# A change to a kernel

A Trainium2 kernel in raw Bass. Each change is traced through the code before it is run; then its result is given, and at the end why.

## The inputs

From the reference program:

~~~python
kernel_name = 'mk_seq_postln_d1_jaxref_r4_55e439'
~~~

The reference program's inputs, by name, type and shape:

~~~text
L0_attn_x: float32 [2, 2048, 256]
L0_attn_Wq: float32 [1024, 256]
L0_attn_Wk: float32 [1024, 256]
L0_attn_Wv: float32 [256, 256]
L0_attn_Wdl: float32 [192, 256]
L0_attn_Wdt: float32 [16, 256]
L0_attn_Wout: float32 [256, 256]
L0_attn_A_log: float32 [16]
L0_attn_dt_bias: float32 [16]
L0_attn_Lp: float32 [16, 12]
L0_attn_ln_g: float32 [256]
L0_attn_ln_b: float32 [256]
L0_ffn_wf: float32 [256, 256]
L0_ffn_uf: float32 [256, 256]
L0_ffn_bf: float32 [256]
L0_ffn_wi: float32 [256, 256]
L0_ffn_ui: float32 [256, 256]
L0_ffn_bi: float32 [256]
L0_ffn_wc: float32 [256, 256]
L0_ffn_uc: float32 [256, 256]
L0_ffn_bc: float32 [256]
L0_ffn_wo: float32 [256, 256]
L0_ffn_uo: float32 [256, 256]
L0_ffn_bo: float32 [256]
L0_ffn_in_c: float32 [256]
~~~

## The kernel

This version passes the check below. Parts that the changes do not touch are left out, as marked.

~~~python
import numpy as np
import concourse.bass as bass
from concourse import mybir
from contextlib import ExitStack
P = 128
F32 = mybir.dt.float32
F32R = mybir.dt.float32r
ALU = mybir.AluOpType
ACT = mybir.ActivationFunctionType
AX = mybir.AxisListType
H = 16
LV = 12
NL = LV + 1
NT = 4096
NC = NT // P
CB = 16
NSG = NC // 2
NG = 4 * NC
# ... lines 19 to 32 left out
STEPS = range(-3, NG + 13)
FIRST_FFN = NG - 1
SPLIT_AT = [NG - 16 + i for i in (0, 1, 2, 3, 4, 5, 6, 8)]
SPLIT = [0, 4, 1, 5, 2, 6, 3, 7]
def token_jobs(s):
    out = []
    for d, j in ((12, 7), (0, 0), (0, 1), (1, 2), (3, 8), (5, 3), (7, 4), (8, 5)):
        if j == 7 and s > NG - 12:
            d = 10
        n = s + 11 - d
        if n % 8 == 0 and (0 if j == 7 else 1) <= n // 8 < NSG:
            out.append((n // 8, j))
    return out
# ... lines 46 to 51 stand in the diff
    return (s - d) // 4 if s >= d and (s - d) % 4 == 0 and (s - d) // 4 < NC else None
def split_x_at(s):
    return (s + 13) // 8 if s % 8 == 3 and 2 <= (s + 13) // 8 < NSG else None
def misc_jobs(s):
# ... lines 56 to 63 stand in the diff
            out += [("state", ci, 0)]
    for sg, j in token_jobs(s):
        if j == 3:
            out += [("cgt", sg, 0)]
        if j == 5:
            out += [("cft", sg, 0)]
    for sg, j in token_jobs(s):
# ... lines 71 to 73 left out
MISC = {}
for _s in range(-4, NG):
    for _job in misc_jobs(_s) if _s > -4 else [("tok", 0, 0), ("tok", 0, 1), ("cgt", 0, 0), ("cft", 0, 0)]:
        MISC[_job] = (len(MISC) % 2, len(MISC) // 2)
INTER = {ci: n for n, ci in enumerate([c for c in range(NC) if c % CB])}
STATE = {ci: n for n, ci in enumerate([c for c in range(NC) if c % CB < CB - 1])}
MERGE = {ci: n for n, ci in enumerate([c for c in STATE if c % 4 == 3])}
def runs(cc):
    out = []
    for l in [l for l in range(4) if cc >> l & 1]:
        if out and out[-1][0] + out[-1][2] == l:
            out[-1][2] += 1
        else:
            out.append([l, bin(cc & (1 << l) - 1).count("1"), 1])
# ... lines 88 to 106 left out
EARLY = {NG - 5: ("t", 0, 0), NG - 4: ("x", 0, 0, 0, 0), NG - 3: ("t", 0, 1)}
FIRST_BIAS = NG - 6
# ... lines 109 to 111 left out
def units_at(s):
    n = s - FIRST_FFN
    if s in EARLY:
        return [EARLY[s]]
    return [] if n < 0 else [u for g in (GROUPS[n:] if s == STEPS[-1] else GROUPS[n:n + 1]) for u in g]
def program(nc, x, xT, wqk, wtok, wout, wffn, cst, bcv, fv, out):
    ctx = ExitStack()
# ... lines 119 to 124 stand in the diff
            return ctx.enter_context(nc.semaphore(name))
        banks = [ctx.enter_context(nc.psum_tensor(f"bank{i}", [P, 512], F32)) for i in range(8)]
        XP, YB, MB = banks[1:5], banks[5], banks[6:8]
        xs = sb("xs", [P, NC, 256])
        wH, wL = [sb(n, [P, 2, 2048], F32R) for n in ("wH", "wL")]
        wtH, wtL = [sb(n, [P, 2, 464], F32R) for n in ("wtH", "wtL")]
        xt = [sb(f"xt{i}", [P, 2, 256]) for i in range(2)]
        wo = sb("wo", [P, 2, 256])
        cs = sb("cs", [P, C_CT])
        bv = sb("bv", [P, B_END])
# ... lines 135 to 142 stand in the diff
        rs1 = sb("rs1", [P, 1])
        st2 = sb("st2", [P, 6])
        mv2 = sb("mv2", [P, 2])
        lr2 = sb("lr2", [P, 1])
        rs2 = sb("rs2", [P, 1])
        b0 = sb("b0", [P, 2, 3])
        c0H, c0L = [sb(n, [P, 2, 2], F32R) for n in ("c0H", "c0L")]
        mv3 = sb("mv3", [P, NC, 2])
        rs3 = sb("rs3", [P, NC])
        lr3 = sb("lr3", [P, NC])
        nm3 = sb("nm3", [P, NC])
        nb3 = sb("nb3", [P, NC])
# ... lines 155 to 175 left out
        KT = [KT0, sb1("KT1", [P, 8, 256])]
        Kt = sb1("Kt", [P, 1024])
        cB = [sb1(f"cB{i}", [P, 4, 2, 128]) for i in range(2)]
        zt = sb1("zt", [P, 4, 256])
        S = sb1("S", [P, 4, 4, 48])
# ... lines 181 to 183 left out
        W = sb1("W", [P, H, 128])
        zs = [sb1(f"zs{i}", [P, 256]) for i in range(2)]
        first.close()
        yT = [sb(f"yT{t}", [P, 2, 512]) for t in range(2)]
        ys = [[[sb(f"{n}{t}{i}", [P, 2, 512], F32R) for t in range(2)] for n in ("yH", "yL")] for i in range(2)]
        yH, yL = [[[ys[i][n][t] for i in range(2)] for t in range(2)] for n in range(2)]
        gb = [[sb(f"g{i}{n}", [P, 512]) for n in range(3)] for i in range(2)]
        c1 = [sb(f"c1{i}", [P, 2, 512]) for i in range(2)]
        c1H, c1L, c2H, c2L = [[sb(f"{n}{i}", [P, 2, 512], F32R) for i in range(2)] for n in ("c1H", "c1L", "c2H", "c2L")]
        cu = [sb(f"cu{i}", [P, 256]) for i in range(2)]
        hh = [sb(f"hh{i}", [P, 512]) for i in range(2)]
        st3 = sb("st3", [P, 4, 6])
        ident = cs[:, C_ID:C_ID + 128]
        c0 = fvs[:, 6:8]
        ring = [banks[0:3], [banks[3], banks[6], banks[7]]]
        wt0 = W[:, :, :].rearrange("p h t -> p (h t)")[:, 0:928].rearrange("p (k n) -> p k n", k=2)
        w0 = [t[:, :, :].rearrange("p m t -> p (m t)") for t in (QT[1], KT[1])]
        def kt(ap):
            return ap.rearrange("(k p) n -> p k n", p=P)
        xv = x.rearrange("(n p) d -> p n d", p=P)
        ov = out.rearrange("(t n p) d -> p t n d", t=2, p=P)
        l_wt, l_cst, l_wo, l_out, l_c = sem("l_wt"), sem("l_cst"), sem("l_wo"), sem("l_out"), sem("l_c")
        l_bv, l_b2 = sem("l_bv"), sem("l_b2")
# ... lines 207 to 216 stand in the diff
        a_wh, a_xh, a_ea, a_qk = sem("a_wh"), sem("a_xh"), sem("a_ea"), sem("a_qk")
        a_u, a_l1, a_lw, a_ln = sem("a_u"), sem("a_l1"), sem("a_lw"), sem("a_ln")
        a_dv, a_dec, a_coef = sem("a_dv"), sem("a_dec"), sem("a_coef")
        a_e = sem("a_e")
        a_wf, a_c0, a_yh, a_g = sem("a_wf"), sem("a_c0"), sem("a_yh"), sem("a_g")
        a_c1, a_c2, a_hh, a_nb, a_out = sem("a_c1"), sem("a_c2"), sem("a_hh"), sem("a_nb"), sem("a_out")
        d_own, d_wl, d_pre, d_abs = sem("d_own"), sem("d_wl"), sem("d_pre"), sem("d_abs")
        d_lp = sem("d_lp")
        d_gg, d_tm, d_ll = sem("d_gg"), sem("d_tm"), sem("d_ll")
        d_red, d_ct = sem("d_red"), sem("d_ct")
        d_w, d_yt, d_S = sem("d_w"), sem("d_yt"), sem("d_S")
# ... lines 228 to 234 stand in the diff
        g_wf, g_c0, g_c1l, g_c2l, g_hh, g_rs3 = [sem(n) for n in ("g_wf", "g_c0", "g_c1l", "g_c2l", "g_hh", "g_rs3")]
        m_free = [sem("m_free0"), sem("m_free1")]
        def wcol(n, mt=None):
            return slice(256 * n + 128 * mt, 256 * n + 128 * mt + 128) if mt is not None else slice(256 * n, 256 * n + 256)
        block = ctx.enter_context(nc.Block())
        @block.sync
        def _(e):
            def load_x(sg):
                e.dma_start(xs[:, 2 * sg:2 * sg + 2, :], xv[:, 2 * sg:2 * sg + 2, :]).then_inc(l_x[sg], 16)
            def load_xt(sg):
                e.dma_start(xt[sg % 2][:, :, :], kt(xT)[:, :, 256 * sg:256 * sg + 256]).then_inc(l_xt[sg % 2], 16)
            def load_wf(i):
                if i < 2:
                    e.wait_ge(g_xl, NSG - 2 + i)
# ... lines 249 to 252 left out
            def load_coefs(sg):
                m, u = MISC["cft", sg, 0]
                e.wait_ge(m_free[m], u + 1)
                e.dma_start(scr.rearrange("a l c t -> (a l) (c t)"), cT[:, :]).then_inc(l_sc, 16)
                e.wait_ge(l_sc, 16 * sg + 16)
                for c in range(2):
                    ci = 2 * sg + c
                    if ci in INTER:
                        if ci >= 2 and ci - 2 in INTER:
                            for h in range(2):
                                m, u = MISC["inter", ci - 2, h]
                                e.wait_ge(m_free[m], u + 1)
                        for a in range(8):
                            e.dma_start(cB[c][16 * a:16 * a + 16, :, :, :].rearrange("p l u t -> p (l u) t"),
# ... lines 267 to 278 stand in the diff
                    e.wait_ge(g_yl, t + 1)
                else:
                    e.wait_ge(d_yl, TURN[blk - 1, t] - 1)
                s4 = xscr[4 * c0:4 * c0 + 16, :, :].rearrange("g f (k j t) -> j f k g t", k=2, j=4)
                for j in range(4):
                    for k in range(2):
                        e.dma_start(yT[t][32 * j:32 * j + 32, k, :].rearrange("f (g t) -> f g t", g=16),
                                    s4[j, :, k, :, :]).then_inc(l_yT[t], 16)
# ... lines 287 to 308 left out
            for s in STEPS:
                for i in [i for i in range(8) if s == (NG - 20 if i < 2 else NG - 17 + i)]:
                    load_wf(i)
                for sg, j in token_jobs(s):
                    if j == 5:
                        load_coefs(sg)
                        if sg + 2 < NSG:
                            load_x(sg + 2)
                if (sg := split_x_at(s)) is not None and sg + 2 < NSG:
                    e.wait_ge(g_xl, sg)
                    load_xt(sg + 2)
                if s in (NG - 8, NG - 7):
# ... lines 321 to 326 stand in the diff
            for n in range(16):
                if n == 2:
                    for t in range(2):
                        load_turned(3, t)
                e.wait_ge(a_out, n + 1)
                if n == 15:
                    e.wait_ge(d_out, 1)
                e.dma_start(ov[:, :, n, :], xs[:, n:n + 17:16, :]).then_inc(l_out, 16)
# ... lines 335 to 337 left out
        def wf_landed(n):
            return 16 * (NSG // 2 + n // 2 + 1)
        @block.tensor
        def _(e):
            def mm(o, a, b, start=True, stop=True):
                return e.matmul(o, a, b, start=start, stop=stop)
            def tr(o, i):
                return e.transpose(o, i, ident)
# ... lines 346 to 349 left out
            def exponents(ci):
# ... lines 351 to 355 left out
                e.wait_ge(a_qk, min(4 * ci + 9, 8 * NSG))
# ... lines 357 to 362 left out
                m.then_inc(p_x, 1)
            def scores(ci, u):
                c, b = ci % 2, (ci // 2) % 2
                e.wait_ge(a_e, 4 * ci + 2 * u + 2)
                for n in range(8):
                    r, j, q = 64 * (n % 2), n // 2, 4 * u + n // 2
                    m = mm(XP[2 * u + n % 2][:, 128 * j:128 * j + 128], KT[b][r:r + 64, q, 128 * c:128 * c + 128],
                           QT[b][r:r + 64, q, 128 * c:128 * c + 128])
                m.then_inc(p_sc, 1)
            def weigh(ci, u):
                sg, c = ci // 2, ci % 2
                e.wait_ge(d_w, 4 * ci + 2 * u + 2)
                if u == 0:
                    m, n = MISC["tok", sg, c]
                    e.wait_ge(m_free[m], n + 1)
                    if ci:
                        e.wait_ge(d_oo, ci)
                    if ci == 0:
                        e.wait_ge(g_v0, 3)
                for k in range(2):
                    for n in range(4):
                        h = 8 * k + 4 * u + n
                        v = 192 * k + 48 * n + 16 * u
                        y = e.matmul(YB[32 * n:32 * n + 32, 128 * k:128 * k + 128], V[sg % 3][:, c, v:v + 32],
# ... lines 387 to 403 stand in the diff
                    e.wait_ge(d_S, MERGE[ci - 1] + 1)
                else:
                    m, u = MISC["state", ci - 1, 0]
                    e.wait_ge(m_free[m], u + 1)
                for k in range(2):
                    m, u = MISC["inter", ci, k]
                    e.wait_ge(m_free[m], u)
                for l, i, w in runs(cc):
                    for i in range(i, i + w):
                        for o in range(2):
                            for n in range(4):
                                for k in range(2):
                                    r = slice(64 * k, 64 * k + 64)
                                    t = e.matmul(MB[MISC["inter", ci, k][0]][32 * n:32 * n + 32, 128 * i:128 * i + 128],
# ... lines 418 to 422 left out
            def turn_coefs(sg):
                m, u = MISC["cft", sg, 0]
                e.wait_ge(a_coef, sg + 1)
                e.wait_ge(m_free[m], u)
                for c in range(2):
                    t = tr(MB[m][0:64, 128 * c:128 * c + 128], cf[:, c, :])
                t.then_inc(p_cf, 1)
            def state(ci):
# ... lines 431 to 440 stand in the diff
                        k = 64 * h
                        t = e.matmul(MB[m][k:k + 64, 16 * q:16 * q + 16], Kt[:, 128 * q + k:128 * q + k + 64],
                                     Vw[b][:, c, 128 * h + 16 * q:128 * h + 16 * q + 16], start=True, stop=True,
                                     tile_position=(0, k))
                t.then_inc(p_st, 1)
            def out_proj(ci):
                e.wait_ge(d_yt, ci + 1)
# ... lines 448 to 452 left out
            def decays(sg):
                m, u = MISC["cgt", sg, 0]
                e.wait_ge(d_gg, sg + 1)
                e.wait_ge(m_free[m], u)
                g2 = ng[:, :, 0, 0:H]
                mm(MB[m][:, 0:32], cs[:, C_TRI:C_TRI + 128], g2)
                mm(MB[m][:, 32:64], cs[:, C_ONE:C_ONE + 128], g2)
                for c in range(2):
                    t = mm(MB[m][:, 64 + 128 * c:192 + 128 * c], ng[:, c, :, :].rearrange("p q h -> p (q h)"),
                           cs[:, C_TRI:C_TRI + 128])
                t.then_inc(p_cg, 1)
            def first_tokens():
                e.wait_ge(l_xt[0], 16)
                e.wait_ge(d_lp, 1)
                for c in range(2):
                    m, u = MISC["tok", 0, c]
                    for k in range(2):
                        y = mm(MB[m][:, 0:464], xt[0][:, k, 128 * c:128 * c + 128], wt0[:, k, :], k == 0, k == 1)
                    y.then_inc(p_tok, 1)
            def first_project(j):
# ... lines 473 to 478 left out
                if j >= 2:
                    e.wait_ge(a_qk, j - 1)
# ... lines 481 to 485 left out
            def tokens(sg):
# ... lines 487 to 490 left out
                for c in range(2):
                    m, u = MISC["tok", sg, c]
                    if u:
                        e.wait_ge(m_free[m], u)
                    t = slice(128 * c, 128 * c + 128)
                    for k in range(2):
                        y = mm3(MB[m][:, 0:464], xH[b][:, k, t], xL[b][:, k, t], wtH[:, k, :], wtL[:, k, :], k == 0, k == 1)
                    y.then_inc(p_tok, 1)
            def project(sg, j):
# ... lines 500 to 507 left out
                if not project_bank(j):
                    e.wait_ge(a_qk, 8 * sg + (j - 1 if j % 4 == 1 else j))
# ... lines 510 to 517 left out
            def first_bias():
                e.wait_ge(a_qk, 8 * NSG)
# ... lines 520 to 528 left out
            def gate_x(blk, t, mt, n):
# ... lines 530 to 534 left out
                elif idx == 0 and n == 1:
                    e.wait_ge(d_w, 4 * NC)
                if n == 0:
                    if blk:
                        e.wait_ge(d_yl, TURN[blk, t] - 1)
                    else:
                        e.wait_ge(g_yl, t + 1)
                if idx == 1 and n:
                    e.wait_ge(m_free[n - 1], len([m for m, u in MISC.values() if m == n - 1]))
# ... lines 544 to 570 left out
            def outputs(n):
# ... lines 572 to 579 left out
                else:
                    e.wait_ge(d_oo, NC)
# ... lines 582 to 604 left out
                first_project(j)
            turn_coefs(0)
            for s in STEPS:
                ci, n = s // 4, s % 4
                if 0 <= ci < NC and n == 0:
                    exponents(ci)
                if (c1 := chunk_at(s, 4)) is not None:
# ... lines 612 to 619 stand in the diff
                        if ci in INTER:
                            inter(ci)
                if (c1 := chunk_at(s, 6)) is not None:
                    out_proj(c1)
                for sg, j in token_jobs(s):
                    if j == 3:
                        decays(sg)
                for sg, j in project_jobs(s):
                    project(sg, j)
                if n == 3 and ci in STATE:
# ... lines 630 to 648 left out
        def _(e):
            def act(o, i, f, **kw):
                return e.activation(o, i, f, **kw)
            def split_x(sg):
# ... lines 653 to 656 left out
                act(xH[i][:, :, :], xt[sg % 2][:, :, :], ACT.Copy).then_inc(a_xh, 1)
            def split_wq(i):
                e.wait_ge(l_wq[i], 32)
                c = slice(512 * i, 512 * i + 512)
                for k in range(2):
                    act(wH[:, k, c], w0[k][:, c], ACT.Copy).then_inc(a_wh, 1)
            def project(sg, j):
                n = 5 * (j % 2) if sg == 0 else project_bank(j)
                b, q = sg % 2, j % 2 == 0
                m0 = j if q else 8 + j - 1
                src = banks[n][:, :].rearrange("p (m t) -> p m t", m=2)
                e.wait_ge(p_proj, 8 * sg + j + 1)
                if sg == 1 and j == 0:
                    e.wait_ge(d_wl, 5)
# ... lines 671 to 676 stand in the diff
                    act(KT[b][:, m0 - 8:m0 - 6, :], src, ACT.Copy).then_inc(a_qk, 1)
            def tokens(sg, j):
                b = sg % 2
                if j == 0:
                    for c in range(2):
                        m, u = MISC["tok", sg, c]
                        e.wait_ge(d_pre, 2 * sg + c + 1)
                        if sg < 3 and c == 0:
                            e.wait_ge(g_v0, sg + 1)
                        if sg >= 3 and c == 0:
                            e.wait_ge(p_y, 4 * (sg - 3) + 4)
                        for u in range(2):
                            v = act(V[sg % 3][:, c, 192 * u:192 * u + 192].rearrange("p (n o d) -> p o n d", n=4, o=3)[:, 0:3:2],
                                    MB[m][:, 128 * u:128 * u + 128].rearrange("p (o n d) -> p o n d", o=2, n=4), ACT.Copy)
                        v.then_inc(m_free[m], 1)
# ... lines 692 to 701 left out
                if j == 4:
                    e.wait_ge(d_ll, sg + 1)
                    if sg >= 2:
                        m, u = MISC["state", max(c for c in STATE if c < 2 * sg - 2), 0]
                        e.wait_ge(m_free[m], u + 1)
# ... lines 707 to 721 left out
            def turn_coefs(sg):
                m, u = MISC["cft", sg, 0]
                e.wait_ge(p_cf, sg + 1)
                if sg >= 1:
                    e.wait_ge(l_sc, 16 * sg)
                act(cT[:, :], MB[m][0:64, 0:256], ACT.Copy).then_inc(m_free[m], 1)
            def exps(ci):
                e.wait_ge(p_x, ci + 1)
                if ci:
# ... lines 731 to 743 stand in the diff
                act(wH[:, :, wcol(SPLIT[i])], xt[i % 2][:, :, :], ACT.Copy).then_inc(a_wf, 1)
            def turn_block(blk, t):
                i = blk % 2
# ... lines 747 to 753 stand in the diff
                    act(yH[t][i][:, k, :], yT[t][:, k, :], ACT.Copy).then_inc(a_yh, 1)
            def gate(blk, t, mt, n):
                y, idx = blk % 2, 4 * blk + 2 * t + mt
                e.wait_ge(p_gate, 3 * idx + n + 1)
                if n == 0:
                    if idx == 0:
                        e.wait_ge(d_b0, 1)
# ... lines 761 to 772 left out
                if t == 0:
# ... lines 774 to 776 left out
                    act(c1H[y][:, mt, :], c1[y][:, mt, :], ACT.Copy).then_inc(a_c1, 1)
                else:
# ... lines 779 to 781 left out
                    act(c2H[y][:, mt, :], gb[mt][1][:, :], ACT.Copy).then_inc(a_c2, 1)
            def gate_h(h, n):
# ... lines 784 to 789 left out
                if n == 2:
                    e.wait_ge(d_c2, 8 + h)
                    act(c2H[1][:, 1, r], gb[1][1][:, r], ACT.Copy).then_inc(a_c2, 1)
# ... lines 793 to 796 left out
            def out_norm(n):
                e.wait_ge(g_rs3, n + 1)
                act(nb3[:, n:n + 17:16], nm3[:, n:n + 17:16], ACT.Copy, scale=-1.0).then_inc(a_nb, 1)
                e.wait_ge(a_nb, n + 1)
                for c in (n, n + 16) if n < 15 else (n,):
                    a = act(xs[:, c, :], xs[:, c, :], ACT.Identity, scale=rs3[:, c:c + 1], bias=nb3[:, c:c + 1])
# ... lines 803 to 807 left out
            act(wtH[:, :, :], wt0, ACT.Copy).then_inc(a_wh, 1)
# ... lines 809 to 825 left out
            turn_coefs(0)
            for s in STEPS:
                if 0 <= s < NG and s % 4 == 0:
                    exps(s // 4)
                if s == 0:
                    tokens(1, 1)
                if (sg := split_x_at(s)) is not None:
# ... lines 833 to 840 stand in the diff
                    if j == 5:
                        turn_coefs(sg)
                if s == -1:
                    tokens(1, 0)
                for sg, j in token_jobs(s):
                    if (sg, j) not in ((1, 0), (1, 1)):
                        tokens(sg, j)
# ... lines 848 to 864 left out
        def _(e):
            made = 0
            summed = {}
            def tt(o, a, b, op):
                return e.tensor_tensor(o, a, b, op)
            def stt(o, a, s, b, op0, op1):
                return e.scalar_tensor_tensor(out=o, in0=a, scalar=s, in1=b, op0=op0, op1=op1)
            def split_wq(i, n):
                c = slice(512 * i, 512 * i + 512)
                for k in range(2):
                    e.wait_ge(a_wh, 2 + 2 * n + k)
                    tt(wL[:, k, c], w0[k][:, c], wH[:, k, c], ALU.subtract).then_inc(d_wl, 1)
            def softplus(sg):
                nonlocal made
                e.wait_ge(a_lw, sg + 1)
                for a in (1.0, -1.0):
                    e.tensor_scalar(t1[:, :, :], (t2 if a > 0 else t1)[:, :, :], a, None, ALU.add).then_inc(d_own, 1)
                    made += 1
                    e.wait_ge(d_own, made)
                tt(t1[:, :, :], t1[:, :, :], t2[:, :, :], ALU.subtract).then_inc(d_own, 1)
                made += 1
                e.wait_ge(d_own, made)
                tt(t4[:, :, :], t4[:, :, :], t1[:, :, :], ALU.mult).then_inc(d_own, 1)
                made += 1
                e.wait_ge(d_own, made)
                tt(t3[:, :, :], t3[:, :, :], t4[:, :, :], ALU.subtract).then_inc(d_own, 1)
                made += 1
                e.wait_ge(d_own, made)
# ... lines 893 to 898 stand in the diff
                    hs = slice(8 * k + 4 * u, 8 * k + 4 * u + 4)
                    tt(W[:, hs, :], XP[2 * u + k][:, :].rearrange("p (h t) -> p h t", h=4), E[:, hs, :],
                       ALU.mult).then_inc(d_w, 1)
            def inter(ci):
                nonlocal made
                cc, c = ci % CB, ci % 2
                n = bin(cc).count("1")
                e.wait_ge(p_in, INTER[ci] + 1)
                e.wait_ge(l_cB[c], 128 * len([i for i in INTER if i <= ci and i % 2 == c]))
                for k in range(2):
                    m, u = MISC["inter", ci, k]
                    for l, i, w in runs(cc):
                        src = MB[m][:, 128 * i:128 * i + 128 * w].rearrange("p (l t) -> p l t", l=w)
# ... lines 912 to 915 left out
                        z = tt(o, src, cB[c][:, l:l + w, k, :], ALU.mult)
                    z.then_inc(m_free[m], 1)
                for k in range(2):
                    m, u = MISC["inter", ci, k]
                    e.wait_ge(m_free[m], u + 1)
                if n == 4:
                    tt(zt[:, 0:2, :], zt[:, 0:2, :], zt[:, 2:4, :], ALU.add).then_inc(d_own, 1)
                if n == 3:
                    tt(zt[:, 0, :], zt[:, 0, :], zt[:, 2, :], ALU.add).then_inc(d_own, 1)
# ... lines 925 to 927 left out
                if n > 1:
                    tt(zs[ci % 2][:, :], zt[:, 0, :], zt[:, 1, :], ALU.add).then_inc(d_own, 1)
                    made += 1
                summed[ci] = made
            def turn_y(ci):
                e.wait_ge(p_y, 2 * ci + 2)
                if ci:
                    e.wait_ge(p_op, ci)
                if ci in INTER:
                    e.wait_ge(d_own, summed[ci])
                    tt(yt[:, :], YB[:, 0:256], zs[ci % 2][:, :], ALU.add).then_inc(d_yt, 1)
                else:
                    e.tensor_copy(yt[:, :], YB[:, 0:256]).then_inc(d_yt, 1)
            def state(ci):
                nonlocal made
                cc, sg, c, b = ci % CB, ci // 2, ci % 2, (ci // 2) % 2
                nb, z = cc.bit_length(), ((cc + 1) & -(cc + 1)).bit_length() - 1
                def part(l):
                    return S[:, l, :, :].rearrange("p n (o d) -> p o n d", o=3)[:, 0:3:2]
                m, u = MISC["state", ci, 0]
# ... lines 948 to 952 left out
                if nb:
                    for o in range(2):
                        s4 = S[:, 0:nb, :, 32 * o:32 * o + 16]
                        tt(s4, s4, bc(dec[b][:, c, 4 * o:4 * o + 4], 1, nb).unsqueeze(3).broadcast_to([P, nb, 4, 16]),
                           ALU.mult).then_inc(d_own, 1)
                        made += 1
                    e.wait_ge(d_own, made)
                e.wait_ge(p_st, STATE[ci] + 1)
                src = MB[m][:, 0:128].rearrange("p (o n d) -> p o n d", o=2, n=4)
                if z == 0:
                    e.tensor_copy(part(0), src).then_inc(m_free[m], 1)
                else:
                    tt(part(z), src, part(0), ALU.add).then_inc(m_free[m], 1)
                for l in range(1, z):
                    if l == 1:
                        e.wait_ge(m_free[m], u + 1)
                    last = l == z - 1
                    tt(S[:, z, :, :], S[:, z, :, :], S[:, l, :, :], ALU.add).then_inc(d_S if last else d_own, 1)
# ... lines 971 to 975 left out
                else:
                    e.wait_ge(m_free[m], u + 1)
            def out_proj(ci):
# ... lines 979 to 982 left out
                tt(oo[:, :], YB[:, 256:512], xs[:, ci, :], ALU.add).then_inc(d_oo, 1)
                e.wait_ge(d_oo, ci + 1)
                e.bn_stats(st1[:, :], oo[:, :]).then_inc(d_own, 1)
# ... lines 986 to 988 left out
            def normalise(ci):
                nonlocal made
                e.wait_ge(g_rs1, ci + 1)
                if ci:
                    e.wait_ge(g_x1, ci)
                else:
                    e.wait_ge(l_b2, 32)
                stt(oo[:, :], oo[:, :], mv1[:, 0:1], bv[:, B_G:B_G + 256], ALU.subtract, ALU.mult).then_inc(d_own, 1)
                made += 1
                e.wait_ge(d_own, made)
                stt(oo[:, :], oo[:, :], rs1[:, 0:1], bv[:, B_B:B_B + 256], ALU.mult, ALU.add).then_inc(d_nn, 1)
# ... lines 1000 to 1017 stand in the diff
                if j == 0:
                    for c in range(2):
                        m, u = MISC["tok", sg, c]
                        e.wait_ge(p_tok, 2 * sg + c + 1)
                        tt(pre[:, c, :], MB[m][:, 256:464], bv[:, B_BI:B_BI + 208], ALU.add).then_inc(d_pre, 1)
                if j == 1:
                    e.wait_ge(d_pre, 2 * sg + 2)
                    stt(t1[:, :, :], pre[:, :, :], -1.0, pre[:, :, :], ALU.mult, ALU.max).then_inc(d_abs, 1)
                if j == 2 and sg == 1:
                    softplus(1)
                if j == 8:
                    if sg > 1:
                        e.wait_ge(g_sp, sg - 1)
                    stt(t3[:, :, :], pre[:, :, :], 0.0, t3[:, :, :], ALU.max, ALU.add).then_inc(d_own, 1)
# ... lines 1032 to 1037 left out
                    tt(ng[:, :, :, 0:H], bc(sp4[:, :, :, LV], 2, 4), eA[:, :].unsqueeze(1).unsqueeze(1).broadcast_to([P, 2, 4, H]),
                       ALU.mult).then_inc(d_gg, 1)
                    e.tensor_scalar(t1[:, :, :], t3[:, :, :], TINY, None, ALU.max).then_inc(d_tm, 1)
                    e.tensor_scalar(t4[:, :, :], pre[:, :, :], LN2_64, 0.0, ALU.add, ALU.min).then_inc(d_own, 1)
                    made += 1
                if j == 3:
                    m, u = MISC["cgt", sg, 0]
# ... lines 1045 to 1048 left out
                    e.tensor_copy(cgt[:, :], MB[m][:, 0:320]).then_inc(m_free[m], 1)
                if j == 4:
                    m, u = MISC["cgt", sg, 0]
                    cg = cgt[:, 0:32].rearrange("p (c h) -> p c h", c=2)
                    tot = cgt[:, 32:64].rearrange("p (c h) -> p c h", c=2)
                    e.wait_ge(m_free[m], u + 1)
# ... lines 1055 to 1058 left out
                    tt(dcol[:, :, :], cg, tot, ALU.subtract).then_inc(d_own, 1)
                    made += 1
                    tt(t2[:, :, :], t2[:, :, :], t4[:, :, :], ALU.add).then_inc(d_own, 1)
# ... lines 1062 to 1064 left out
                    tt(ll[:, :, :].rearrange("p c (h l) -> p (c h) l", l=NL), t2v, bc(cgt[:, 0:32], 2, NL),
                       ALU.subtract).then_inc(d_ll, 1)
            def turn_levels(ci):
# ... lines 1068 to 1076 left out
                if ci >= 2:
                    e.wait_ge(p_x, ci - 1)
                e.wait_ge(d_own, made)
                e.transpose(CT[c][:, :], C[:, :, :].rearrange("p h l -> p (h l)")).then_inc(d_ct, 1)
            def first_bias():
                e.wait_ge(p_b0, 1)
                tt(b0[:, :, :].rearrange("p m n -> p (m n)"),
                   banks[0][:, 0:12].rearrange("p (n t) -> p n t", t=2)[:, :, 0], fvs[:, 0:6], ALU.add).then_inc(d_b0, 1)
            def turn_block(blk, t):
                i = blk % 2
                for k in range(2):
                    e.wait_ge(a_yh, 2 * TURN[blk, t] + k + 1)
                    y = tt(yL[t][i][:, k, :], yT[t][:, k, :], yH[t][i][:, k, :], ALU.subtract)
                y.then_inc(d_yl, 1)
            def cells(blk, t, mt):
# ... lines 1092 to 1094 left out
                tt(gb[i][1][:, :], gb[i][1][:, :], gb[i][2][:, :], ALU.mult).then_inc(d_own, 1)
                made += 1
                if t == 0:
# ... lines 1098 to 1101 left out
                    stt(c1[y][:, mt, :], gb[i][0][:, :], c0[:, mt:mt + 1], gb[i][1][:, :], ALU.mult,
                        ALU.add).then_inc(d_c1, 1)
                else:
                    tt(gb[i][0][:, :], gb[i][0][:, :], c1[y][:, mt, :], ALU.mult).then_inc(d_own, 1)
                    made += 1
                    e.wait_ge(d_own, made)
                    tt(gb[i][1][:, :], gb[i][0][:, :], gb[i][1][:, :], ALU.add).then_inc(d_c2, 1)
                    if blk == 3:
                        e.wait_ge(a_c2, 2 * blk + mt + 1)
                        tt(c2L[y][:, mt, :], gb[i][1][:, :], c2H[y][:, mt, :], ALU.subtract).then_inc(d_c2l, 1)
            def cells_h(h):
# ... lines 1113 to 1116 left out
                tt(i, i, c, ALU.mult).then_inc(d_own, 1)
                tt(f, f, c1[1][:, 1, r], ALU.mult).then_inc(d_own, 1)
                made += 2
                e.wait_ge(d_own, made)
                tt(i, f, i, ALU.add).then_inc(d_c2, 1)
                e.wait_ge(a_c2, 8 + h)
                tt(c2L[1][:, 1, r], i, c2H[1][:, 1, r], ALU.subtract).then_inc(d_c2l, 1)
            def outputs(n):
# ... lines 1125 to 1129 left out
                tt(cu[i][:, :], Ba[:, 0:256], bv[:, B_BO:B_BO + 256], ALU.add).then_inc(d_y[0], 1)
# ... lines 1131 to 1134 left out
                tt(h3, Bb[:, :].rearrange("p (t n) -> p t n", t=2), bc(cu[i][:, :], 1, 2), ALU.add).then_inc(d_y[1], 1)
            def out_stats(n):
# ... lines 1137 to 1140 left out
                else:
                    e.wait_ge(a_hh, n + 1)
                    dst = xs[:, n:n + 17:16, :]
                    tt(dst, dst, hh[i][:, :].rearrange("p (t n) -> p t n", t=2), ALU.add).then_inc(d_own, 1)
                    made += 1
                    e.wait_ge(d_own, made)
                for t in range(2):
                    e.bn_stats(st3[:, 2 * i + t, :], xs[:, n + 16 * t, :]).then_inc(d_own, 1)
# ... lines 1149 to 1152 left out
            def last_norm():
                e.wait_ge(g_rs3, 16)
                e.tensor_scalar(xs[:, 31, :], xs[:, 31, :], mv3[:, 31, 0:1], rs3[:, 31:32], ALU.subtract,
                                ALU.mult).then_inc(d_out, 1)
            e.wait_ge(l_wt, 16)
            e.wait_ge(l_bv, 16)
            tt(wt0[:, :, 256:464], wt0[:, :, 256:464], bc(bv[:, B_LP:B_LP + 208], 1, 2), ALU.mult).then_inc(d_lp, 1)
            tokens(0, 0)
            tokens(0, 1)
            e.wait_ge(a_wh, 1)
            tt(wtL[:, :, :], wt0, wtH[:, :, :], ALU.subtract).then_inc(d_wl, 1)
            softplus(0)
            tokens(0, 8)
            split_wq(0, 0)
            tokens(0, 3)
            tokens(0, 4)
# ... lines 1169 to 1174 stand in the diff
                    weights(s // 4, s % 4 - 1)
                if NG - 8 <= s < NG and s % 4 == 1:
                    weights(s // 4, 0)
                    weights(s // 4, 1)
                for sg, j in token_jobs(s - 1):
                    if j == 5 or j == 7 and sg < NSG - 1:
                        turn_levels(2 * sg + (j - 5) // 2)
                if s == NG - 7:
                    turn_levels(NC - 1)
# ... lines 1184 to 1203 left out
                if 0 <= s < NG and s % 4 == 1 and s // 4 in INTER:
                    inter(s // 4)
                if 0 <= s < NG and s % 4 == 3 and s // 4 in STATE:
                    state(s // 4)
                for sg, j in token_jobs(s):
                    tokens(sg, j)
                if (ci := chunk_at(s, 8)) is not None:
                    normalise(ci)
                if (ci := chunk_at(s, 9)) is not None:
                    outer_stats(ci)
# ... lines 1214 to 1219 stand in the diff
            def tt(o, a, b, op):
                return e.tensor_tensor(o, a, b, op)
            def split_x(sg):
                e.wait_ge(a_xh, sg)
                if sg >= 3:
                    e.wait_ge(p_proj, 8 * (sg - 2) + 8)
                i = sg % 2
                tt(xL[i][:, :, :], xt[sg % 2][:, :, :], xH[i][:, :, :], ALU.subtract).then_inc(g_xl, 1)
            def softplus(sg):
                nonlocal made
                e.wait_ge(a_lw, sg + 1)
                e.tensor_scalar(t1[:, :, :], t2[:, :, :], 1.0, None, ALU.add).then_inc(g_own, 1)
                made += 1
                e.wait_ge(g_own, made)
                e.tensor_scalar(t1[:, :, :], t1[:, :, :], -1.0, None, ALU.add).then_inc(g_own, 1)
                made += 1
                e.wait_ge(g_own, made)
                tt(t1[:, :, :], t1[:, :, :], t2[:, :, :], ALU.subtract).then_inc(g_own, 1)
                made += 1
                e.wait_ge(g_own, made)
                tt(t4[:, :, :], t4[:, :, :], t1[:, :, :], ALU.mult).then_inc(g_own, 1)
                made += 1
                e.wait_ge(g_own, made)
                tt(t3[:, :, :], t3[:, :, :], t4[:, :, :], ALU.subtract).then_inc(g_sp, 1)
            def decayed_values(sg):
# ... lines 1245 to 1247 left out
                for c in range(2):
                    m, u = MISC["tok", sg, c]
                    e.wait_ge(m_free[m], u + 1)
                if sg >= 2:
                    e.wait_ge(p_st, STATE[max(c for c in STATE if c < 2 * sg - 2)] + 1)
                for c in range(2):
                    for u in range(2):
                        w = tt(Vw[b][:, c, 128 * u:128 * u + 128].rearrange("p (o n d) -> p o n d", o=2, n=4),
                               V[sg % 3][:, c, 192 * u:192 * u + 192].rearrange("p (n o d) -> p o n d", n=4, o=3)[:, 0:3:2],
                               bc(dv[:, c, 8 * u:8 * u + 8].rearrange("p (o n) -> p o n", o=2), 3, 16), ALU.mult)
                w.then_inc(g_vw, 1)
            def levels(sg, c):
                ci = 2 * sg + c
                if ci >= 2:
                    e.wait_ge(p_x, ci - 1)
                m, u = MISC["cgt", sg, 0]
                e.wait_ge(m_free[m], u + 1)
                tt(AT[c][:, :, :], cs[:, C_AT:C_AT + 512].rearrange("p (j s) -> p j s", j=4),
                   bc(cgt[:, 64 + 128 * c:192 + 128 * c], 1, 4), ALU.add).then_inc(g_at, 1)
# ... lines 1267 to 1271 left out
                tt(prod[:, :, :, :], bc(l3[:, :, 0:4], 2, 8),
                   bc(cs[:, C_M8:C_M8 + 32].rearrange("p (s l) -> p s l", l=4), 1, H), ALU.add).then_inc(g_prod, 1)
            def root(rs, lr, var, done):
                nonlocal made
                n = list(var.shape)[1]
                tt(lr, var, cs[:, C_EPS:C_EPS + 1].broadcast_to([P, n]), ALU.add).then_inc(g_own, 1)
                made += 1
                e.wait_ge(g_own, made)
                tt(rs, lr, cs[:, C_HALF:C_HALF + 1].broadcast_to([P, n]), ALU.pow).then_inc(done, 1)
            def gates(blk, t, mt):
                y = blk % 2
                if t == 0:
# ... lines 1284 to 1286 left out
                    tt(c1L[y][:, mt, :], c1[y][:, mt, :], c1H[y][:, mt, :], ALU.subtract).then_inc(g_c1l, 1)
                elif blk < 3:
# ... lines 1289 to 1291 left out
                    tt(c2L[y][:, mt, :], gb[mt][1][:, :], c2H[y][:, mt, :], ALU.subtract).then_inc(g_c2l, 1)
            def outputs(n):
                e.wait_ge(a_hh, n + 1)
                dst = xs[:, n:n + 17:16, :]
                tt(dst, dst, hh[n % 2][:, :].rearrange("p (t n) -> p t n", t=2), ALU.add).then_inc(g_hh, 1)
# ... lines 1297 to 1300 left out
            for n, i in enumerate((1, 3)):
# ... lines 1302 to 1306 left out
                for k in range(2):
                    e.wait_ge(a_wh, 6 + 2 * n + k)
                    tt(wL[:, k, c], w0[k][:, c], wH[:, k, c], ALU.subtract).then_inc(g_wl, 1)
            decayed_values(0)
            for s in STEPS:
                if s == NG - 12:
                    e.wait_ge(a_c0, 1)
                    tt(c0L[:, :, :], bc(c0, 2, 2), c0H[:, :, :], ALU.subtract).then_inc(g_c0, 1)
                for u in units_at(s):
# ... lines 1316 to 1319 left out
                    elif u[0] == "t" and u[1] == 0:
                        for k in range(2):
                            e.wait_ge(a_yh, 2 * u[2] + k + 1)
                            y = tt(yL[u[2]][0][:, k, :], yT[u[2]][:, k, :], yH[u[2]][0][:, k, :], ALU.subtract)
                        y.then_inc(g_yl, 1)
                    elif u[0] == "o":
                        if u[1] < 16 and u[1] not in (13, 15):
                            outputs(u[1])
                        if 0 <= u[1] - 1 < 16:
# ... lines 1329 to 1334 left out
                            tt(nm3[:, r], mv3[:, r, 0], rs3[:, r], ALU.mult).then_inc(g_rs3, 1)
# ... lines 1336 to 1341 left out
                    if j == 2 and sg > 1:
                        softplus(sg)
                    if j == 5:
                        decayed_values(sg)
                    if j in (5, 7):
                        levels(sg, (j - 5) // 2)
                if (ci := chunk_at(s, 8)) is not None:
# ... lines 1349 to 1355 stand in the diff
                if s in SPLIT_AT:
                    i = SPLIT_AT.index(s)
                    c = wcol(SPLIT[i])
                    e.wait_ge(a_wf, i + 1)
                    tt(wL[:, :, c], xt[i % 2][:, :, :], wH[:, :, c], ALU.subtract).then_inc(g_wf, 1)
def constants():
    c = np.zeros((P, C_END), np.float32)
# ... lines 1363 to 1391 left out
def kernel(**a):
# ... lines 1393 to 1416 left out
    aps = [nc.dram_tensor("in_" + k, v.shape, F32, kind="ExternalInput").ap() for k, v in data.items()]
    aps.append(nc.dram_tensor("out_0", (NT, 256), F32, kind="ExternalOutput").ap())
# ... lines 1419 to 1421 left out
~~~

## The check

Each version is built for the chip and then run in the instruction-level simulator with its race detector on. The run must end, and the outputs must be finite and agree with the reference within bounds. A version can fail by a data race, a semaphore race, a deadlock, NaN or inf, wrong values, a read of memory that it has not written, or a refusal by the build. The simulator fills memory that was never written with NaN and refuses most reads of bytes that still belong to an earlier tile.

## Change 1, to the kernel above

~~~diff
--- before.py
+++ after.py
@@ -46,6 +46,12 @@
 def project_jobs(s):
     sg, j = (s + 9) // 8, (s + 9) % 8
     return [(sg, j)] if 1 <= sg < NSG else []
+def key_jobs(s):
+    out = []
+    for d, q in ((7, 0), (4, 1), (3, 2), (0, 3)):
+        if (s + d) % 8 == 0 and 1 <= (s + d) // 8 < NSG:
+            out.append(((s + d) // 8, q))
+    return out
 def project_bank(j):
     return 1 if j % 4 == 0 else 0
 def chunk_at(s, d):
@@ -56,8 +62,6 @@
     out = []
     if 0 <= s < NG:
         ci, cc = s // 4, (s // 4) % CB
-        if s % 4 == 0 and cc < CB - 1:
-            out += [("keys", ci, 0), ("keys", ci, 1)]
         if s % 4 == 1 and cc:
             out += [("inter", ci, 0), ("inter", ci, 1)]
         if s % 4 == 3 and cc < CB - 1:
@@ -119,6 +123,7 @@
     with ctx:
         scr = nc.dram_tensor("scr", (8, 8, 2, 128), F32, kind="Internal").ap()
         xscr = nc.dram_tensor("xscr", (4 * NC, 32, 256), F32, kind="Internal").ap()
+        kscr = nc.dram_tensor("kscr", (4 * NSG, 32, 2048), F32, kind="Internal").ap()
         def sb(name, shape, dt=F32):
             return ctx.enter_context(nc.sbuf_tensor(name, shape, dt))
         def sem(name):
@@ -135,8 +140,8 @@
         fvs = sb("fvs", [P, 8])
         yt = sb("yt", [P, 256])
         oo = sb("oo", [P, 256])
-        x1 = sb("x1", [P, 256])
-        tx = [sb(f"tx{i}", [P, 256]) for i in range(2)]
+        tx = sb("tx", [P, 256])
+        kx = sb("kx", [P, 512])
         st1 = sb("st1", [P, 6])
         mv1 = sb("mv1", [P, 2])
         lr1 = sb("lr1", [P, 1])
@@ -207,10 +212,11 @@
         l_wq = [sem(f"l_wq{i}") for i in range(4)]
         l_xt = [sem(f"l_xt{i}") for i in range(2)]
         l_sc, l_cB = sem("l_sc"), [sem("l_cB0"), sem("l_cB1")]
-        l_tx, l_yT = [sem("l_tx0"), sem("l_tx1")], [sem("l_yT0"), sem("l_yT1")]
+        l_tx, l_yT = sem("l_tx"), [sem("l_yT0"), sem("l_yT1")]
+        l_kx, l_k0, l_Kt = sem("l_kx"), sem("l_k0"), sem("l_Kt")
         l_x = [sem(f"l_x{i}") for i in range(NSG)]
         p_tok, p_proj, p_cg = sem("p_tok"), sem("p_proj"), sem("p_cg")
-        p_sc, p_x, p_y, p_kt = sem("p_sc"), sem("p_x"), sem("p_y"), sem("p_kt")
+        p_sc, p_x, p_y = sem("p_sc"), sem("p_x"), sem("p_y")
         p_in, p_st, p_op, p_cf = sem("p_in"), sem("p_st"), sem("p_op"), sem("p_cf")
         g_v0, g_s0 = sem("g_v0"), sem("g_s0")
         p_b0, p_gate, p_o = sem("p_b0"), sem("p_gate"), sem("p_o")
@@ -228,7 +234,7 @@
         d_oo, d_mv1, d_nn, d_mv2, d_x2 = [sem(n) for n in ("d_oo", "d_mv1", "d_nn", "d_mv2", "d_x2")]
         d_b0, d_y, d_c1, d_c2 = sem("d_b0"), [sem("d_y0"), sem("d_y1")], sem("d_c1"), sem("d_c2")
         d_c2l, d_mv3, d_out = sem("d_c2l"), sem("d_mv3"), sem("d_out")
-        d_tx, d_yl, g_yl = sem("d_tx"), sem("d_yl"), sem("g_yl")
+        d_tx, d_yl, g_yl, d_kx = sem("d_tx"), sem("d_yl"), sem("g_yl"), sem("d_kx")
         g_xl, g_sp, g_vw = sem("g_xl"), sem("g_sp"), sem("g_vw")
         g_own, g_wl, g_at, g_prod, g_ng = [sem(n) for n in ("g_own", "g_wl", "g_at", "g_prod", "g_ng")]
         g_rs1, g_x1, g_rs2 = sem("g_rs1"), sem("g_x1"), sem("g_rs2")
@@ -267,12 +273,25 @@
                                         scr[a, :, c, :].partition_broadcast(16)).then_inc(l_cB[c], 16)
             def store_turned(ci):
                 e.wait_ge(d_tx, ci + 1)
-                e.dma_start(xscr[4 * ci:4 * ci + 4, :, :].rearrange("i f c -> (i f) c"), tx[ci % 2][:, :]).then_inc(
-                    l_tx[ci % 2], 16)
+                e.dma_start(xscr[4 * ci:4 * ci + 4, :, :].rearrange("i f c -> (i f) c"), tx[:, :]).then_inc(l_tx, 16)
+            def store_keys(sg, q):
+                e.wait_ge(d_kx, 4 * sg + q + 1)
+                src, done = (kx[:, :], l_kx) if sg else (W[:, 4 * q:4 * q + 4, :].rearrange("p h t -> p (h t)"), l_k0)
+                e.dma_start(kscr[4 * sg:4 * sg + 4, :, 512 * q:512 * q + 512].rearrange("i t c -> (i t) c"),
+                            src).then_inc(done, 16)
+            def load_keys(ci):
+                sg, c = ci // 2, ci % 2
+                e.wait_ge(l_kx, 64 * sg) if sg else e.wait_ge(l_k0, 64)
+                if STATE[ci]:
+                    e.wait_ge(p_st, STATE[ci])
+                for j in range(4):
+                    b = 128 * c + 32 * j
+                    e.dma_start(Kt[32 * j:32 * j + 32, :].rearrange("t (q i f) -> t q i f", q=8, i=4),
+                                kscr[4 * sg:4 * sg + 4, :, :].rearrange("i t (q b) -> t q i b", q=8)[:, :, :, b:b + 32]
+                                ).then_inc(l_Kt, 16)
             def load_turned(blk, t):
                 c0 = 16 * t + 4 * blk
-                for i in range(2):
-                    e.wait_ge(l_tx[i], 16 * (c0 // 2 + 2))
+                e.wait_ge(l_tx, 16 * (c0 + 4))
                 if blk == 0:
                     e.wait_ge(p_proj, 8 * NSG)
                 elif blk == 1:
@@ -321,6 +340,14 @@
                     load_turned(0, s - NG + 8)
                 if (ci := chunk_at(s, 11)) is not None:
                     store_turned(ci)
+                for q in range(4) if s == -2 else ():
+                    store_keys(0, q)
+                for sg, q in key_jobs(s):
+                    store_keys(sg, q)
+                if 0 <= s < NG and s % 8 == 3 and s // 4 + 1 in STATE:
+                    load_keys(s // 4 + 1)
+                if 0 < s < NG and s % 8 == 0 or s == -1:
+                    load_keys(max(s, 0) // 4)
                 if s in (NG - 2, NG + 5):
                     for t in range(2):
                         load_turned(1 if s < NG else 2, t)
@@ -387,17 +414,6 @@
                                      W[:, h, :], start=u == 0 and k == 0, stop=u == 1,
                                      tile_position=(0, 32 * n), skip_group_check=True)
                 y.then_inc(p_y, 1)
-            def keys(ci):
-                c, b = ci % 2, (ci // 2) % 2
-                if c == 0:
-                    e.wait_ge(a_qk, 8 * (ci // 2) + 8)
-                for n in range(2):
-                    m, u = MISC["keys", ci, n]
-                    if u:
-                        e.wait_ge(m_free[m], u)
-                    for q in range(4):
-                        t = tr(MB[m][:, 128 * q:128 * q + 128], KT[b][:, 4 * n + q, 128 * c:128 * c + 128])
-                    t.then_inc(p_kt, 1)
             def inter(ci):
                 cc, c, b = ci % CB, ci % 2, (ci // 2) % 2
                 if ci - 1 in MERGE:
@@ -431,10 +447,7 @@
                 sg, c, b = ci // 2, ci % 2, (ci // 2) % 2
                 m, u = MISC["state", ci, 0]
                 e.wait_ge(m_free[m], u)
-                km, ku = MISC["keys", ci, 0]
-                e.wait_ge(m_free[km], ku + 1)
-                km, ku = MISC["keys", ci, 1]
-                e.wait_ge(m_free[km], ku + 1)
+                e.wait_ge(l_Kt, 64 * (STATE[ci] + 1))
                 e.wait_ge(g_vw, sg + 1)
                 for q in range(8):
                     for h in range(2):
@@ -612,8 +625,6 @@
                     weigh(c1, 0)
                     weigh(c1, 1)
                 if 0 <= ci < NC:
-                    if n == 0 and ci in STATE:
-                        keys(ci)
                     if n == 1:
                         scores(ci, 0)
                         scores(ci, 1)
@@ -671,6 +682,8 @@
                     e.wait_ge(g_wl, 4)
                 if sg >= 2 and j == 0:
                     e.wait_ge(p_sc, 4 * (sg - 2) + 4)
+                if sg >= 2 and j == 1:
+                    e.wait_ge(d_kx, 4 * (sg - 2) + 4)
                 if q:
                     act(QT[b][:, m0:m0 + 2, :], src, ACT.Copy, scale=0.125).then_inc(a_qk, 1)
                 else:
@@ -731,13 +744,6 @@
                     e.wait_ge(d_w, 4 * ci)
                 for q in range(4):
                     act(E[:, :, 32 * q:32 * q + 32], XP[q][:, :].rearrange("p (h t) -> p h t", h=H), ACT.Exp).then_inc(a_e, 1)
-            def keys(ci):
-                for n in range(2):
-                    m, u = MISC["keys", ci, n]
-                    e.wait_ge(p_kt, 2 * STATE[ci] + n + 1)
-                    if ci - 1 in STATE and n == 0:
-                        e.wait_ge(p_st, STATE[ci - 1] + 1)
-                    act(Kt[:, 512 * n:512 * n + 512], MB[m][:, :], ACT.Copy).then_inc(m_free[m], 1)
             def split_ffn(i):
                 e.wait_ge(l_xt[i % 2], wf_landed(i))
                 e.wait_ge(p_proj, 8 * (NSG - 1) + i + 1)
@@ -747,7 +753,7 @@
                 e.wait_ge(l_yT[t], 128 * (blk + 1))
                 if blk == 0:
                     e.wait_ge(p_in, INTER[NC - 3] + 1)
-                    e.wait_ge(p_kt, 2 * STATE[NC - 3] + 2)
+                    e.wait_ge(d_kx, 4 * NSG - 4)
                 if blk >= 2:
                     e.wait_ge(p_o, 2 * (4 * (blk - 2) + 4))
                 for k in range(2):
@@ -833,8 +839,6 @@
                     split_x(sg)
                 if s == NG - 12:
                     act(c0H[:, :, :], bc(c0, 2, 2), ACT.Copy).then_inc(a_c0, 1)
-                if 0 <= s < NG and s % 4 == 0 and s // 4 in STATE:
-                    keys(s // 4)
                 for sg, j in project_jobs(s):
                     project(sg, j)
                 for sg, j in token_jobs(s):
@@ -893,6 +897,8 @@
             def weights(ci, u):
                 e.wait_ge(p_sc, 2 * ci + u + 1)
                 e.wait_ge(a_e, 4 * ci + 4)
+                if ci == 0:
+                    e.wait_ge(l_k0, 64)
                 if ci:
                     e.wait_ge(p_y, 2 * ci + u - 1)
                 for k in range(2):
@@ -1000,18 +1006,28 @@
             def outer_stats(ci):
                 nonlocal made
                 e.wait_ge(g_x1, ci + 1)
-                e.bn_stats(st2[:, :], x1[:, :]).then_inc(d_own, 1)
+                e.bn_stats(st2[:, :], xs[:, ci, :]).then_inc(d_own, 1)
                 made += 1
                 e.wait_ge(d_own, made)
                 e.bn_aggr(mv2[:, :], st2[:, :]).then_inc(d_mv2, 1)
             def outer_norm(ci):
                 e.wait_ge(g_rs2, ci + 1)
-                e.tensor_scalar(xs[:, ci, :], x1[:, :], mv2[:, 0:1], rs2[:, 0:1], ALU.subtract, ALU.mult).then_inc(d_x2, 1)
+                e.tensor_scalar(xs[:, ci, :], xs[:, ci, :], mv2[:, 0:1], rs2[:, 0:1], ALU.subtract, ALU.mult).then_inc(d_x2, 1)
             def turn_result(ci):
                 e.wait_ge(d_x2, ci + 1)
-                if ci >= 2:
-                    e.wait_ge(l_tx[ci % 2], 16 * (ci // 2))
-                e.transpose(tx[ci % 2][:, :], xs[:, ci, :]).then_inc(d_tx, 1)
+                if ci:
+                    e.wait_ge(l_tx, 16 * ci)
+                e.transpose(tx[:, :], xs[:, ci, :]).then_inc(d_tx, 1)
+            def turn_keys(sg, q):
+                e.wait_ge(a_qk, 8 * sg + 2 * q + 2)
+                src = KT[sg % 2][:, 2 * q:2 * q + 2, :].rearrange("p m t -> p (m t)")
+                if sg == 0:
+                    o = W[:, 4 * q:4 * q + 4, :].rearrange("p h t -> p (h t)")
+                else:
+                    o = kx[:, :]
+                    if sg > 1 or q:
+                        e.wait_ge(l_kx, 16 * (4 * (sg - 1) + q))
+                e.transpose(o, src).then_inc(d_kx, 1)
             def tokens(sg, j):
                 nonlocal made
                 b = sg % 2
@@ -1169,6 +1185,9 @@
             turn_levels(0)
             split_wq(2, 1)
             for s in STEPS:
+                if s == -2:
+                    for q in range(4):
+                        turn_keys(0, q)
                 if (ci := chunk_at(s, 5)) is not None:
                     turn_y(ci)
                 if 0 <= s < NG - 8 and s % 4 in (1, 2):
@@ -1214,6 +1233,8 @@
                 if (ci := chunk_at(s, 11)) is not None:
                     outer_norm(ci)
                     turn_result(ci)
+                for sg, q in key_jobs(s):
+                    turn_keys(sg, q)
         @block.gpsimd
         def _(e):
             made = 0
@@ -1349,7 +1370,7 @@
                     e.wait_ge(d_nn, ci + 1)
                     if ci % 2 == 0:
                         e.wait_ge(l_x[ci // 2], 16)
-                    tt(x1[:, :], oo[:, :], xs[:, ci, :], ALU.add).then_inc(g_x1, 1)
+                    tt(xs[:, ci, :], oo[:, :], xs[:, ci, :], ALU.add).then_inc(g_x1, 1)
                 if (ci := chunk_at(s, 9)) is not None:
                     e.wait_ge(d_mv2, ci + 1)
                     root(rs2[:, :], lr2[:, :], mv2[:, 1:2], g_rs2)
~~~

### Trace

1. Hunks in order.
 - `key_jobs` is new: (sg,q) at s = 8sg-7, 8sg-4, 8sg-3, 8sg.
 - `misc_jobs` loses both `"keys"` jobs, so slots in `MB` renumber.
 - `kscr`, DRAM (64, 32, 2048), is new.
 - `x1` and two `tx` become one `tx` and `kx` [P, 512].
 - Semaphores: `l_tx` becomes single; `l_kx`, `l_k0`, `l_Kt`, `d_kx` are new; `p_kt` goes.
 - SP gains `store_keys` and `load_keys`; `load_turned` waits on the one `l_tx`.
 - PE loses `keys`; `state` waits on `l_Kt`.
 - ACT `project` waits on `d_kx` at j == 1; ACT `keys` goes; `turn_block` swaps `p_kt` for `d_kx`.
 - DVE: `weights(0)` waits on `l_k0`; the outer norm works on `xs`; `turn_result` uses the single `tx`; `turn_keys` is new.
 - GpSimd writes `x1` into `xs` in place.

2. Space. Old per partition: x1 1024 + tx 2048 = 3072 bytes. New: tx 1024 + kx 2048 = 3072. No growth in SBUF.

3. Slot renumbering. `MISC[_job] = (len(MISC) % 2, len(MISC) // 2)`. Keys came in pairs, so removal keeps every bank parity and lowers u for both banks alike. Each later tenant waits `m_free[m], u`, and `gate_x` takes its count from `MISC`. No printed line still names `"keys"`.

4. Layout. `turn_keys` does 32x32 block transposes: kx[32i+t, 256m+32B+f] = KT[32i+f, 2q+m, 32B+t]. The store puts it in kscr[4sg+i, t, 512q+...]. The load gives Kt[32j+t, 128q+32i+f] = KT[32i+f, q, 128c+32j+t], which is the token-major key that `state` reads. Values are right. The Trainium skill's VectorE page says its transpose works only in 32x32 blocks, and the code relies on exactly that.

5. First group through `W`. `wt0` is a view of `W`. Does `turn_keys(0, q)` destroy it early? DVE has passed `tokens(0, 0)`, which waits `p_tok` 1 and 2 (both `first_tokens` products), and `a_wh` 1 (the `wtH` copy). Its own `wtL` read is earlier, and `softplus(0)`, which lies between, waits on `d_own` counts raised by DVE instructions after that read. `weights` waits `l_k0, 64` before overwriting, and that count needs all four stores.

6. Production of keys. ACT fills KT pair q at j = 2q+1, so `a_qk` reaches 8sg+2q+2, the value waited for. For sg 1 the projections run at s = 0, 2, 4, 6 and the turns at 1, 4, 5, 8. ACT's rewrite for sg ≥ 2 waits `d_kx, 4 * (sg - 2) + 4`; for sg 2 this is 4, all turns of sg 0. Closed.

7. `kx` reuse. Turn (1,0) has no store before it; turn (1,1) waits `l_kx` 16, turn (2,0) waits 64, turn (15,3) waits 16·59 = 944. Only one store is in flight, so no mixed increments meet a wait. `load_keys(2)` waits 64, `load_keys(30)` waits 960. The DMA page asks for the full completion count before a dependent DMA, and these waits give it.

8. `Kt` reuse. `load_keys(ci)` waits `p_st, STATE[ci]`; `state` waits `l_Kt, 64 * (STATE[ci] + 1)`. Chunk 0: no wait, then 64. Chunk 16: `STATE` is 15, since chunk 15 is skipped at s = 59. Chunk 30: 29 states done, then 1920. Every even chunk is in `STATE`.

9. Could SP block the ring? At s = 8sg-6 `load_coefs(sg)` waits for `inter(2sg-1)`, done by DVE at 8sg-3. DVE before then needs the store of q0 (SP at 8sg-7, already issued) and turns q1 at 8sg-4. Turn q2 comes at the end of 8sg-3, after `inter`. `state(2sg-2)` at 8sg-5 needs the load issued at 8sg-8 (for sg 1, the one issued at s = -1). `turn_result` at 8sg-5 needs the store from 8sg-9; the next, at 8sg-1, needs the one from 8sg-5. No cycle.

10. `load_turned`: `l_tx, 16 * (c0 + 4)`. Block 0, t = 1 needs chunks to 19, stored at s = 87. Block 2 needs 27, stored at 119, before s = 133. Block 3 runs after the loop. Each turn waits for the preceding store, so counts are ordinal.

11. In-place `xs`. DVE adds `xs[:, ci, :]` in `out_proj` before `d_nn`; GpSimd then overwrites it; `outer_stats` waits `g_x1`; `outer_norm` waits `g_rs2`, which follows `d_mv2`. Ordered.

12. Overlay of the second phase. `turn_block(0)` waits `d_kx` 60, all turns of KT[0] through sg 14, and `p_in` of chunk 29; PE writes complete in issue order, so earlier score matmuls are past. Overlays of KT[1] rest partly on left-out lines; `d_w, 4 * NC` in `gate_x` covers DVE past s = 120.

13. The new load operand. Source `"i t (q b) -> t q i b"` sliced to 32 columns: steps and counts [2048, 32], [256, 8], [65536, 4], [1, 32]. Can any two dims merge? 8·256 = 2048 would join q under t; f ends at 32 while i steps 65536 and q steps 256. The run of 32 does not fill 256. As written there are four dims. The destination is [row, 32] by a contiguous 1024, which is written in four dims to match.

14. How do the other DMAs look? `load_turned` has the same kind of source, f, k, g, t, with steps 256, 128, 8192, 1. It loops `for k in range(2)` and hands over `f g t`, three dims. The cB load folds `p l u t -> p (l u) t`, three dims. `load_xt`, `load_x` and the output store have three at most. The printed plain DMAs all stay at three; `load_keys` alone is written with four. The Trainium skill does not say what count a plain DMA may carry. The extra k loop serves no ordering purpose, since all eight transfers share one wait of 128, which points to a limit of the builder's pattern matching.

15. Weighing. Synchronisation, layout and space all close; the riskiest new order, `Kt` refilled under `state`, closes on `e.wait_ge(p_st, STATE[ci])`. What stays open is the transfer of `load_keys`, written in four dims, unlike every other printed DMA, and it would be met first, at build. The forecast is a refusal there, likely rather than certain, with a pass the alternative.

Verdict before the run: the build refuses it (chance of passing: 42 in 100).

### Result

The version passed the check.

## Why change 1 passed

A near version failed with a data race:

~~~text
RaceCondition: Single-core race (core 0)
WRITE(Kt) without proper synchronization with prior op WRITE(Kt) that updates l_Kt to 16, but this WRITE only waited on l_Kt >= 0. Both are SDMA packets (numbered per (queue, engine) ring, over the whole run, in the order their producers registered them): prior is packets on HWDGE queue of SP (qSPDynamicHW) engines 0,1,2,3,4,5,6,7,8,9,10,11,12,13,14,15 (#35 on engine 0); current is packets on HWDGE queue of SP (qSPDynamicHW) engines 0,1,2,3,4,5,6,7,8,9,10,11,12,13,14,15 (#39 on engine 0): same ring (engine 0), but no packet from #35 up to (not including) #39 carries DMB or WB, and a bit on the [cut]
[cut]
~~~

From that version to this one:

~~~diff
--- before.py
+++ after.py
@@ -347,5 +347,5 @@
                 if 0 <= s < NG and s % 8 == 3 and s // 4 + 1 in STATE:
                     load_keys(s // 4 + 1)
-                if 0 <= s < NG and s % 8 == 0 or s == -1:
+                if 0 < s < NG and s % 8 == 0 or s == -1:
                     load_keys(max(s, 0) // 4)
                 if s in (NG - 2, NG + 5):
~~~

The riskiest new access is the refill of `Kt` by `load_keys`. It holds because each chunk in `STATE` is loaded once, and each load after the first waits `e.wait_ge(p_st, STATE[ci])`. That is the completion of the `state` matmuls, which themselves waited `l_Kt, 64 * (STATE[ci] + 1)`, so the earlier load had fully landed.

The guard `if STATE[ci]:` leaves chunk 0 without a wait on `p_st` (its only wait is `l_k0, 64`, for the stores), so chunk 0 must be loaded only once. In this version s == -1 gives `load_keys(0)`, and `0 < s < NG and s % 8 == 0` starts at s = 8 with `load_keys(2)`.

The near version had `0 <= s`, so s = 0 called `load_keys(0)` again. Its four DMAs rewrote `Kt` with no wait on `l_Kt` or `p_st`. That fits the message: a `WRITE(Kt)` that "only waited on l_Kt >= 0" after one that took `l_Kt` to 16. Packets #35 and #39 on engine 0 are likely the same j of the two calls, four DMAs apart. The second call would also have put 64 surplus counts on `l_Kt`, so later waits could pass one load early.

The rule comes from the message and the DMA page: the same ring does not order two DMAs' writes; a completion wait does.

On a chip. No chip run of this version is shown, and a pass in the simulator leaves that open.

The trace in hindsight. Steps 14 and 15 went wrong. They made the four dims of `"i t (q b) -> t q i b"`, as written, a ground for refusal, reasoning from the `for k in range(2)` loop in `load_turned` to a limit of three. No printed line gives such a limit; step 14 itself says the Trainium skill does not say. The build accepted the transfer. The other printed DMAs show only that three dims are used, not that four fail.

Step 8 closed the real risk with `p_st, STATE[ci]` and the `l_Kt` count, but did not count the calls for chunk 0, the one load with no wait on `p_st`. Listing the trips s = -1, 3, 8, 11 would have shown one call per chunk and why `0 < s` matters.

Step 9 misplaced one trip: in `token_jobs` the pair `(8, 5)` puts `load_coefs(sg)` at s = 8sg-3, not 8sg-6. Its finding of no cycle still holds, since the stores and loads that DVE and PE need before `inter(2sg-1)` are issued by SP at 8sg-4 or earlier.

Step 4 says the load places `128q+32i+f`; that and the recounted waits in steps 6, 7, 8 and 10 stand.

To carry over. When a prologue trip is split off a loop that refills a single buffer by DMA, list the calls per buffer fill and check that the trip whose wait is skipped happens exactly once. A dim count unlike its neighbours is no ground for a refusal without a stated limit.
